# A change to a kernel

A Trainium2 kernel in raw Bass. Each change is traced through the code before it is run; then its result is given, and at the end why.

## The inputs

From the reference program:

~~~python
kernel_name = 'mk_vit_tower_d1_tok_img768_r4_e442e7'
~~~

The reference program's inputs, by name, type and shape:

~~~text
x: float32 [64, 3, 224, 224]
L0_tok_W: float32 [192, 768]
L0_tok_b: float32 [192]
L0_attn_qkv_w: float32 [576, 192]
L0_attn_qkv_b: float32 [576]
L0_attn_ln_g: float32 [192]
L0_attn_ln_b: float32 [192]
L0_ffn_W1: float32 [8, 768, 192]
L0_ffn_b1: float32 [8, 768]
L0_ffn_W2: float32 [8, 192, 768]
L0_ffn_b2: float32 [8, 192]
L0_ffn_Wr1: float32 [192, 192]
L0_ffn_br1: float32 [192]
L0_ffn_Wr2: float32 [8, 192]
L0_ffn_br2: float32 [8]
~~~

## The kernel

This version passes the check below. Parts that the changes do not touch are left out, as marked.

~~~python
from contextlib import ExitStack
import concourse.bass as bass
from concourse import mybir
F32 = mybir.dt.float32
F16 = mybir.dt.float16
BF16 = mybir.dt.bfloat16
U32 = mybir.dt.uint32
I32 = mybir.dt.int32
U16 = mybir.dt.uint16
ALU = mybir.AluOpType
ACT = mybir.ActivationFunctionType
AX = mybir.AxisListType
P = 128
IMAGES = 64
TOKENS = 196
DIM = 192
HI = DIM - P
PATCH_DIM = 768
PCH = PATCH_DIM // P
HEADS = 12
HEAD_DIM = 16
HG = 4
GROUPS = HEADS // HG
ROWS = 2 * HEAD_DIM
HALF = TOKENS // 2
PAIR = 2
PAIRS = IMAGES // PAIR
COLS = PAIR * TOKENS
TILES = PAIR * 2
STEPS = GROUPS * PAIR
ALL_STEPS = PAIRS * STEPS
BETA = 0.2
# ... lines 33 to 38 stand in the diff
W_SCALE = 2.0 ** 10
BODY_PAIRS = 2
BODY_STEPS = BODY_PAIRS * STEPS
BODIES = PAIRS // BODY_PAIRS
DRAIN = 3
EXPERTS = 8
HIDDEN = 768
FCH = HIDDEN // P
# ... lines 47 to 50 left out
T = 512
TJ = T // P
NT = (2 * ROWS_ALL + EXPERTS * (T - 1)) // T
CAP = ROWS_ALL
# ... lines 55 to 57 left out
PACK = 5 * HIDDEN + 2 * FCH * DIM + DIM
# ... lines 59 to 61 left out
MID = 4
GATE_BLOCKS = 3
def wait(eng, sem, value):
    if not isinstance(value, int) or value > 0:
        eng.wait_ge(sem, value)
# ... lines 67 to 71 left out
        self.there = not isinstance(body, int) or 0 <= self.s < ALL_STEPS
# ... lines 73 to 76 left out
        self.first = k % STEPS == 0
        self.before = body + (k // STEPS) // 2
class Pair:
    def __init__(self, body, kk, ahead):
        k = kk // STEPS + ahead
        self.u = body * BODY_PAIRS + k
        self.there = not isinstance(body, int) or 0 <= self.u < PAIRS
        self.q = k % 2
        self.before = body + k // 2
def run_bodies(eng, step):
    step(0, -1)
    for kk in range(BODY_STEPS):
        step(0, kk)
    with eng.Fori(1, BODIES - 1) as body:
        for kk in range(BODY_STEPS):
            step(body, kk)
    for kk in range(BODY_STEPS + DRAIN):
        step(BODIES - 1, kk)
def attention_phase(nc, x_t, w_tok, w_qk_a, w_qk_b, w_v_a, w_v_b, b_tok, b_qk, b_v, ln_cols, row_consts, ident_in,
                    h_dram, att_dram):
    ctx = ExitStack()
    with ctx:
        def sb(name, shape, dt=F32):
            return ctx.enter_context(nc.sbuf_tensor(name, shape, dt))
        def ps(name, shape, dt=F32):
            return ctx.enter_context(nc.psum_tensor(name, shape, dt))
        def sem(name):
            return ctx.enter_context(nc.semaphore(name))
        wtok = sb("wtok", [P, PCH, DIM])
        wtok_h = sb("wtok_h", [P, PCH, DIM], F16)
        wtok_l = sb("wtok_l", [P, PCH, DIM], F16)
        wqk_a = sb("wqk_a", [P, 2 * GROUPS, P])
# ... lines 109 to 125 stand in the diff
        ident = sb("ident", [P, P])
        ident16 = sb("ident16", [P, P], F16)
# ... lines 128 to 141 left out
        xt_a = sb("xt_a", [P, COLS])
        xt_b = sb("xt_b", [P, COLS])
# ... lines 144 to 154 stand in the diff
        row_max = [sb(f"row_max{i}", [HALF, 2, HG]) for i in range(2)]
        max_parts = [sb(f"max_parts{i}", [HALF, 2, P], F16) for i in range(2)]
        probs = [sb(f"probs{i}", [HALF, HG, 2, TOKENS]) for i in range(2)]
# ... lines 158 to 164 left out
        p_bank = [ps(f"p_bank{i}", [P, 512]) for i in range(2)]
# ... lines 166 to 169 left out
        weights_in = sem("weights_in")
        consts_set = sem("consts_set")
# ... lines 172 to 175 left out
        p_ready = [sem(f"p_ready{i}") for i in range(2)]
# ... lines 177 to 186 left out
        x_high = sem("x_high")
        x_split = sem("x_split")
# ... lines 189 to 197 stand in the diff
        max_ready = sem("max_ready")
        max_hi_ready = sem("max_hi_ready")
# ... lines 200 to 202 left out
        t_ready = sem("t_ready")
        probs_ready = sem("probs_ready")
        o_ready = sem("o_ready")
        mixed_ready = sem("mixed_ready")
        back_ready = sem("back_ready")
# ... lines 208 to 244 stand in the diff
                if pr.there:
                    sp.wait_ge(h_ready, 2 * pr.u + 2)
                    sp.dma_start(rows(h_dram, pr), h_buf[:]).then_inc(h_stored, 16)
            def store_att(pr):
                if pr.there:
                    sp.wait_ge(att_ready, (pr.u + 1) * STEPS)
                    sp.dma_start(rows(att_dram, pr), att[pr.q][:]).then_inc(att_stored[pr.q], 16)
            def step(body, kk):
                k = kk % STEPS
                if kk == -1:
# ... lines 255 to 271 stand in the diff
                    store_h(Pair(body, kk, 2))
            run_bodies(sp, step)
            sp.wait_ge(h_stored, 16 * PAIRS)
            for i in range(2):
                sp.wait_ge(att_stored[i], 16 * PAIRS // 2)
        @block.tensor
        def _(pe):
            pe.wait_ge(wtok_split, 2)
# ... lines 280 to 286 stand in the diff
                    out = p_bank[half][0:HALF, c * DIM:(c + 1) * DIM]
                    for f in range(PCH):
                        nc.tensor.matmul(out, x_hi[:, f, tokens], wtok_h[:, f, :], start=(f == 0), stop=False)
                        nc.tensor.matmul(out, x_hi[:, f, tokens], wtok_l[:, f, :], start=False, stop=False)
                        ins = nc.tensor.matmul(out, x_lo[:, f, tokens], wtok_h[:, f, :], start=False,
                                               stop=(f == PCH - 1))
                    if c == 1:
                        ins.then_inc(p_ready[half], 1)
            def claim(pr, n):
                if n < 2:
                    wait(pe, v_ready, PAIR * (pr.u - 1) + n + 1)
# ... lines 298 to 304 stand in the diff
                    if n == 0:
                        pe.wait_ge(xn_ready, pr.u + 1)
                    bank, ready = claim(pr, n)
                    for c in range(TILES):
                        last = nc.tensor.transpose(bank[:, c * HALF:(c + 1) * HALF], xn[:, c, n, :],
                                                   ident[0:HALF, 0:HALF])
                    last.then_inc(ready, 1)
            def project_qk(pr, i):
                if pr.there:
                    if i == 0:
                        pe.wait_ge(x_split, 4 * (pr.u + 1))
                    bank, ready = claim(pr, 2 + i)
                    out = bank[:, 0:COLS]
                    nc.tensor.matmul(out, wqk_ah[:, i, :], x_ah[:], start=True, stop=False)
# ... lines 319 to 329 stand in the diff
                    for c in tiles:
                        t0 = (2 * im + c) * HALF
                        tokens = slice(t0, t0 + HALF)
                        out = p_bank[im][0:HALF, c * DIM:(c + 1) * DIM]
                        nc.tensor.matmul(out, x_ah[:, tokens], wv_ah[:], start=True, stop=False)
# ... lines 335 to 341 stand in the diff
                if st.there:
                    pe.wait_ge(mixed_ready, st.s + 1)
                    pe.wait_ge(max_rows_ready, min(st.s + 3, ALL_STEPS) if isinstance(st.s, int) else st.s + 3)
                    wait(pe, att_ready, st.s)
                    for u in range(2):
                        last = nc.tensor.transpose(m_bank[0:HALF, u * P:(u + 1) * P],
                                                   mixed[st.odd][:, u * HALF:(u + 1) * HALF], ident[:])
                    last.then_inc(back_ready, 1)
# ... lines 350 to 352 left out
            def scores(st, heads):
                if st.there:
                    if st.first and heads[0] == 0:
                        pe.wait_ge(q_stacked, (st.pair + 1) * STACKED)
                        pe.wait_ge(k_stacked, (st.pair + 1) * STACKED)
                    for hh in heads:
                        head = HG * st.group + hh
                        wait(pe, max_ready, HG * st.s + hh - 1)
                        for u in range(2):
                            last = nc.tensor.matmul(s_bank[hh % 2][0:HALF, u, 0:TOKENS],
# ... lines 363 to 365 left out
                        last.then_inc(s_ready, 1)
            def scores_less_max(st, heads):
                if st.there:
                    if heads[0] == 0:
                        pe.wait_ge(max_rows_ready, st.s + 1)
                    for hh in heads:
                        head = HG * st.group + hh
                        wait(pe, probs_ready, HG * st.s + hh - 1)
                        for v in range(2):
                            out = t_bank[hh % 2][0:HALF, v, 0:TOKENS]
                            last = nc.tensor.matmul(out, k_stack[st.q][:, head, head_cols(st, v)],
                                                    q_stack[st.q][:, head, head_cols(st)], start=True, stop=True)
                        last.then_inc(t_ready, 1)
            def mix(st):
                if st.there:
                    pe.wait_ge(probs_ready, HG * (st.s + 1))
                    if st.first:
                        pe.wait_ge(v_ready, PAIR * (st.pair + 1))
                    wait(pe, mixed_ready, st.s)
                    for v in range(2):
                        for hh in range(HG):
                            last = nc.tensor.matmul(o_bank[32 * hh:32 * hh + 32, 0:TOKENS],
                                                    v_buf[st.q][:, 2 * st.image + v, HG * st.group + hh, :],
                                                    probs[st.odd][:, hh, v, :], start=(v == 0), stop=(v == 1))
                    last.then_inc(o_ready, 1)
            def transpose_max(st):
                if st.there:
                    pe.wait_ge(max_parts_ready, st.s + 1)
                    wait(pe, att_ready, st.s - 2)
                    for u in range(2):
                        last = nc.tensor.transpose(max_tr[:, u, 0:HALF], max_parts[st.odd][:, u, :],
                                                   ident16[0:HALF, 0:HALF])
                    last.then_inc(max_tr_ready, 1)
# ... lines 399 to 406 stand in the diff
                    project_v(Pair(body, kk, 1), 0, (0, 1))
                elif k == 4:
                    project_v(Pair(body, kk, 1), 1, (1,))
# ... lines 410 to 428 stand in the diff
                    for half in range(2):
                        for c in range(2):
                            project_patches(pr, half, c)
                    if pr is first:
                        pe.wait_ge(weights_in, 16 * len(LOADS))
                        pe.wait_ge(consts_set, CONSTS)
                    else:
                        project_v(first, 0, (0, 1))
# ... lines 437 to 443 stand in the diff
                if kk == -1:
                    fill_pipeline()
# ... lines 446 to 458 left out
        def _(dve):
            dve.wait_ge(wtok_in, 16)
            nc.vector.tensor_scalar(wtok_h[:], wtok[:], W_SCALE, None, ALU.mult).then_inc(wtok_split, 1)
# ... lines 462 to 464 left out
            def split_patches(pr, tile):
                if pr.there:
                    cols = slice(tile * HALF, (tile + 1) * HALF)
                    dve.wait_ge(x_hi_ready, TILES * pr.u + tile + 1)
                    nc.vector.tensor_tensor(x_lo[:, :, cols], x_buf[pr.q][:, :, cols], x_hi[:, :, cols], ALU.subtract
# ... lines 470 to 475 stand in the diff
            nc.vector.memset(padded[:], 0.0).then_inc(consts_set, 1)
# ... lines 477 to 496 stand in the diff
                        dve.wait_ge(s_ready, HG * st.s + hh + 1)
                        nc.vector.reduce_max(row_max[st.odd][:, :, hh:hh + 1], s_bank[hh % 2][0:HALF, :, 0:TOKENS],
                                             AX.X).then_inc(max_ready, 1)
            def split_maxima(st):
                if st.there:
                    dve.wait_ge(max_ready, HG * (st.s + 1))
                    wait(dve, max_tr_ready, st.s - 1)
                    parts = max_parts[st.odd][:, :, PARTS:STACK].rearrange("p u (h r) -> p u h r", h=HG)
# ... lines 505 to 510 left out
            def normalise(st):
                if st.there:
# ... lines 513 to 516 left out
                    nc.vector.reciprocal(recip[:], back_tr[:, :, :, HEAD_DIM:HEAD_DIM + 1]).then_inc(recip_ready, 1)
# ... lines 518 to 520 left out
                    nc.vector.tensor_tensor(out.rearrange("p u (h d) -> p u h d", h=HG),
                                            back_tr[:, :, :, 0:HEAD_DIM],
                                            recip[:].to_broadcast([HALF, 2, HG, HEAD_DIM]), ALU.mult
# ... lines 524 to 530 stand in the diff
                    h2 = h_buf[:, 2 * half:2 * half + 2, :]
                    nc.vector.scalar_tensor_tensor(
                        h2, p_bank[half][0:HALF, 0:2 * DIM].rearrange("p (c e) -> p c e", c=2), 1.0 / W_SCALE,
                        btok[:].unsqueeze(1).to_broadcast([HALF, 2, DIM]), ALU.mult, ALU.add).then_inc(h_ready, 1)
            def statistics(pr, half):
                if pr.there:
                    dve.wait_ge(h_ready, 2 * pr.u + half + 1)
                    for c in (2 * half, 2 * half + 1):
                        nc.vector.bn_stats(stats[:, c, :], h_buf[:, c, :]).then_inc(stats_ready, 1)
                    if half == 1:
                        dve.wait_ge(stats_ready, TILES * (pr.u + 1))
                        wait(dve, rstd_ready, pr.u)
                        nc.vector.memset(spacer[:], 0.0)
                        for c in range(TILES):
# ... lines 545 to 551 stand in the diff
            def split_low(pr):
                if pr.there:
                    dve.wait_ge(x_high, 2 * (pr.u + 1))
                    nc.vector.tensor_tensor(x_al[:], xt_a[:], x_ah[:], ALU.subtract).then_inc(x_split, 2)
                    nc.vector.tensor_tensor(x_b[HI:P, :], xt_b[HI:P, :], x_b[HI:P, :], ALU.subtract
                                            ).then_inc(x_split, 2)
            def take_v(pr, im):
# ... lines 559 to 578 stand in the diff
                    if pr is second:
# ... lines 580 to 584 left out
                    if pr is second:
                        take_v(first, 0)
                        take_v(first, 1)
# ... lines 588 to 595 stand in the diff
                    fill_pipeline()
                row_maxima(Step(body, kk, 1), (0, 1))
                normalise(Step(body, kk, -2))
                if kk >= 0:
# ... lines 600 to 605 left out
                    elif k == 5:
                        split_low(Pair(body, kk, 2))
# ... lines 608 to 617 stand in the diff
                    elif k == 3:
# ... lines 619 to 624 left out
        def _(act):
            def high_patches(pr, tile):
                if pr.there:
# ... lines 628 to 634 stand in the diff
                high_patches(Pair(0, 0, 0), tile)
            act.wait_ge(weights_in, 16 * len(LOADS))
            for i in range(2):
                for hh in range(HG):
                    nc.scalar.copy(k_stack[i][PARTS:STACK, hh::HG, :],
                                   rowc[PARTS:STACK, 2 + hh:3 + hh].unsqueeze(2).to_broadcast(
                                       [STACK - PARTS, GROUPS, COLS])).then_inc(max_weights_set, 1)
            act.wait_ge(consts_set, CONSTS)
            def exponentials(st, heads):
                if st.there:
                    if heads[0] == 0:
                        wait(act, o_ready, st.s - 1)
                    for hh in heads:
                        act.wait_ge(t_ready, HG * st.s + hh + 1)
                        nc.scalar.activation(probs[st.odd][:, hh], t_bank[hh % 2][0:HALF, :, 0:TOKENS], ACT.Exp
                                             ).then_inc(probs_ready, 1)
            def copy_mixed(st):
                if st.there:
                    act.wait_ge(o_ready, st.s + 1)
                    wait(act, back_ready, st.s - 1)
                    nc.scalar.copy(mixed[st.odd][:], o_bank[:, 0:TOKENS]).then_inc(mixed_ready, 1)
            def copy_max_rows(st):
                if st.there:
                    act.wait_ge(max_tr_ready, st.s + 1)
                    wait(act, t_ready, HG * (st.s - 1))
                    heads = slice(HG * st.group, HG * (st.group + 1))
                    cols = slice(st.image * TOKENS, (st.image + 1) * TOKENS)
                    out = q_stack[st.q][PARTS:STACK, heads, cols].rearrange("p h (u n) -> p h u n", u=2)
                    nc.scalar.copy(out, max_tr[PARTS:STACK, :, 0:HALF].unsqueeze(1)
# ... lines 664 to 670 stand in the diff
            def split_high(pr):
                if pr.there:
                    act.wait_ge(xt_a_ready, pr.u + 1)
                    nc.scalar.copy(x_ah[:], xt_a[:]).then_inc(x_high, 1)
                    act.wait_ge(xt_b_ready, pr.u + 1)
# ... lines 676 to 700 stand in the diff
                    if u == 1:
                        for tile in range(TILES):
# ... lines 703 to 713 stand in the diff
                    fill_pipeline()
# ... lines 715 to 717 left out
                    high_patches(Pair(body, kk, 2), 2 * k)
# ... lines 719 to 743 stand in the diff
            def inverse_deviation(pr):
                if pr.there:
# ... lines 746 to 750 left out
                    nc.gpsimd.tensor_tensor(var_eps[1][:], var_eps[0][:], eps_sq[:], ALU.add).then_inc(var_ready, 1)
# ... lines 752 to 754 left out
            def layernorm(pr):
                if pr.there:
                    pool.wait_ge(h_ready, 2 * (pr.u + 1))
                    nc.gpsimd.tensor_tensor(centred[:], h_buf[:], meanvar[:, :, 0:1].to_broadcast([HALF, TILES, DIM]),
                                            ALU.subtract).then_inc(centred_ready, 1)
# ... lines 760 to 762 left out
                    for n, f0, c0, nf in ((0, 0, 0, P), (1, P, 0, HI), (1, P, HI, HI)):
                        ins = nc.gpsimd.tensor_tensor(xn[:, :, n, c0:c0 + nf], centred[:, :, f0:f0 + nf],
                                                      rstd[:].unsqueeze(2).to_broadcast([HALF, TILES, nf]), ALU.mult)
                    ins.then_inc(xn_ready, 1)
            def split_patches(pr):
                if pr.there:
                    for tile in (2, 3):
                        cols = slice(tile * HALF, (tile + 1) * HALF)
# ... lines 771 to 791 stand in the diff
                    first = Pair(0, 0, 0)
                    split_patches(first)
# ... lines 794 to 813 stand in the diff
            run_bodies(pool, step)
def expert_phase(nc, h_dram, att_dram, w1_a, w1_b, w2, b1, wr1_a, wr1_b, br1, wr2_a, wr2_b, br2, b2, expert_ids,
                 ident_in, packed, slots, total_rows, out):
    ctx = ExitStack()
    with ctx:
        def sb(name, shape, dt=F32):
            return ctx.enter_context(nc.sbuf_tensor(name, shape, dt))
        def ps(name, shape, dt=F32):
            return ctx.enter_context(nc.psum_tensor(name, shape, dt))
        def sem(name):
            return ctx.enter_context(nc.semaphore(name))
# ... lines 825 to 842 left out
        ident = sb("ident2", [P, P])
# ... lines 844 to 847 left out
        before = sb("before", [P, P], BF16)
# ... lines 849 to 933 left out
        consts_set = sem("consts_set2")
# ... lines 935 to 943 left out
        hi_ready = sem("hi_ready2")
        lo_ready = sem("lo_ready2")
# ... lines 946 to 974 left out
        CONSTS = 18
# ... lines 976 to 989 left out
        def _(sp):
# ... lines 991 to 998 left out
            def load_expert(e):
# ... lines 1000 to 1005 left out
                sp.dma_start(stage_m[i][0:HI], w1_b[0:HI, e]).then_inc(stage_in[i], 16)
# ... lines 1007 to 1217 left out
            def take_low(g):
                q = g % 2
                dve.wait_ge(hi_ready, g + 1)
                nc.vector.tensor_tensor(row[g % RING][:, :, DIM:XROW], xn[q][:], row[g % RING][:, :, 0:DIM], ALU.subtract
                                        ).then_inc(lo_ready, 1)
# ... lines 1223 to 1384 left out
            def take_high(g):
                q = g % 2
                act.wait_ge(xn_ready, g + 1)
                wait(act, sent[g % RING], 64 * (g // RING))
                nc.scalar.copy(row[g % RING][:, :, 0:DIM], xn[q][:]).then_inc(hi_ready, 1)
# ... lines 1390 to 1539 left out
    ln_cols = np.stack([g[:P], b[:P], np.tile(g[P:], 2), np.tile(b[P:], 2)], axis=1)
    row_consts = np.zeros((P, 2 + HG), np.float32)
    tilde = np.arange(P) % ROWS >= HEAD_DIM
    row_consts[:, 0] = np.where(tilde, -BETA * SCALE, (1.0 + BETA) * SCALE)
    row_consts[:, 1] = tilde
    for hh in range(HG):
# ... lines 1546 to 1555 left out
        "b_tok": np.tile(np.asarray(L0_tok_b), (HALF, 1)),
        "b_qk": qkv_b[order].T,
        "b_v": np.tile(qkv_b[2 * DIM:], (HALF, 1)),
# ... lines 1559 to 1583 left out
~~~

## The check

Each version is built for the chip and then run in the instruction-level simulator with its race detector on. The run must end, and the outputs must be finite and agree with the reference within bounds. A version can fail by a data race, a semaphore race, a deadlock, NaN or inf, wrong values, a read of memory that it has not written, or a refusal by the build. The simulator fills memory that was never written with NaN and refuses most reads of bytes that still belong to an earlier tile.

## Change 1, to the kernel above

~~~diff
--- before.py
+++ after.py
@@ -33,6 +33,7 @@
 EPS = 1e-5
 SCALE = HEAD_DIM ** -0.5
 PW = TOKENS + 2
+BLOCKS = 3
 PARTS = 3 * ROWS
 STACK = PARTS + 2 * HG
 MAX_SCALE = 64.0
@@ -109,17 +110,19 @@
         wqk_b = sb("wqk_b", [P, 2 * GROUPS, P])
         wv_a = sb("wv_a", [P, DIM])
         wv_b = sb("wv_b", [P, DIM])
-        wqk_ah = sb("wqk_ah", [P, 2 * GROUPS, P], BF16)
-        wqk_al = sb("wqk_al", [P, 2 * GROUPS, P], BF16)
-        wqk_bh = sb("wqk_bh", [P, 2 * GROUPS, P], BF16)
-        wqk_bl = sb("wqk_bl", [HI, 2 * GROUPS, P], BF16)
+        wqk_ah = sb("wqk_ah", [P, BLOCKS, P], BF16)
+        wqk_al = sb("wqk_al", [P, BLOCKS, P], BF16)
+        wqk_bh = sb("wqk_bh", [P, BLOCKS, P], BF16)
+        wqk_bl = sb("wqk_bl", [P, BLOCKS, P], BF16)
         wv_ah = sb("wv_ah", [P, DIM], BF16)
         wv_al = sb("wv_al", [P, DIM], BF16)
         wv_bh = sb("wv_bh", [P, DIM], BF16)
-        wv_bl = sb("wv_bl", [HI, DIM], BF16)
+        wv_bl = sb("wv_bl", [P, DIM], BF16)
         btok = sb("btok", [HALF, DIM])
         bqk = sb("bqk", [P, 2 * GROUPS])
-        bq_scaled = sb("bq_scaled", [P, GROUPS])
+        bqk_scaled = sb("bqk_scaled", [P, BLOCKS])
+        plain_scale = sb("plain_scale", [P, 1])
+        tilde_scale = sb("tilde_scale", [P, 1])
         bv = sb("bv", [HALF, DIM])
         lnc = sb("lnc", [P, 4])
         rowc = sb("rowc", [P, 2 + HG])
@@ -144,11 +147,13 @@
         x_ah = sb("x_ah", [P, COLS], BF16)
         x_al = sb("x_al", [P, COLS], BF16)
         x_b = sb("x_b", [P, COLS], BF16)
-        padded = sb("padded", [P, 2 * GROUPS * PAIR, PW])
-        beside = sb("beside", [P, 2 * GROUPS * PAIR, TOKENS])
-        qk = sb("qk", [P, 2 * GROUPS * PAIR, TOKENS])
-        qk_hi = sb("qk_hi", [P, 2 * GROUPS * PAIR, TOKENS], F16)
-        qk_lo = sb("qk_lo", [P, 2 * GROUPS * PAIR, TOKENS], F16)
+        padded = sb("padded", [P, BLOCKS * PAIR, PW])
+        beside = sb("beside", [P, BLOCKS * PAIR, TOKENS])
+        tilde = sb("tilde", [P, BLOCKS * PAIR, TOKENS])
+        plain_hi = sb("plain_hi", [P, BLOCKS * PAIR, TOKENS], F16)
+        plain_lo = sb("plain_lo", [P, BLOCKS * PAIR, TOKENS], F16)
+        tilde_hi = sb("tilde_hi", [P, BLOCKS * PAIR, TOKENS], F16)
+        tilde_lo = sb("tilde_lo", [P, BLOCKS * PAIR, TOKENS], F16)
         q_stack = [sb(f"q_stack{i}", [STACK, HEADS, PAIR * TOKENS], F16) for i in range(2)]
         k_stack = [sb(f"k_stack{i}", [STACK, HEADS, PAIR * TOKENS], F16) for i in range(2)]
         v_buf = [sb(f"v_buf{i}", [HALF, TILES, HEADS, 32]) for i in range(2)]
@@ -189,9 +194,11 @@
         v_ready = sem("v_ready")
         padded_ready = sem("padded_ready")
         beside_ready = sem("beside_ready")
-        qk_ready = sem("qk_ready")
-        hi_ready = sem("hi_ready")
-        lo_ready = sem("lo_ready")
+        tilde_ready = sem("tilde_ready")
+        plain_hi_ready = sem("plain_hi_ready")
+        tilde_hi_ready = sem("tilde_hi_ready")
+        plain_lo_ready = sem("plain_lo_ready")
+        tilde_lo_ready = sem("tilde_lo_ready")
         q_stacked = sem("q_stacked")
         k_stacked = sem("k_stacked")
         s_ready = sem("s_ready")
@@ -208,37 +215,47 @@
         recip_ready = sem("recip_ready")
         att_ready = sem("att_ready")
         att_stored = [sem(f"att_stored{i}") for i in range(2)]
-        LOADS = [(wqk_a, w_qk_a), (wqk_b, w_qk_b), (wv_a, w_v_a), (wv_b, w_v_b), (btok, b_tok),
-                 (bqk, b_qk), (bv, b_v), (lnc, ln_cols), (rowc, row_consts), (ident, ident_in)]
-        STACKED = 16 * 3 * HG
-        USES = 6
-        def patch_uses(u):
-            return 1 if isinstance(u, int) and u == 0 else USES * u
-        def v_uses(u):
-            return USES * PAIRS if isinstance(u, int) and u == PAIRS - 1 else USES * u + USES + 1
-        CONSTS = 10 + 2 + 8
+        LOADS = [(wqk_a[:], w_qk_a), (wqk_b[:], w_qk_b), (wv_a[:], w_v_a), (wv_b[:], w_v_b), (btok[:], b_tok),
+                 (bv[:], b_v), (lnc[:], ln_cols), (rowc[:], row_consts), (ident[:], ident_in)]
+        for which in range(2):
+            for hh in range(HG):
+                at = which * HI + hh * HEAD_DIM
+                LOADS.append((bqk[at:at + HEAD_DIM], b_qk[hh * ROWS:hh * ROWS + HEAD_DIM]))
+        STACKED = 16 * 3 * HG * 2
+        USES = (5, 4)
+        def patch_uses(u, b):
+            return 1 if isinstance(u, int) and u == 0 else USES[b] * u
+        def v_uses(u, b):
+            return USES[b] * PAIRS if isinstance(u, int) and u == PAIRS - 1 else USES[b] * u + USES[b] + 1
+        SCALES = 4
+        CONSTS = SCALES + 12 + 3 + 4
         block = ctx.enter_context(nc.Block())
         @block.sync
         def _(sp):
             def load_x(pr):
                 if pr.there:
                     if not isinstance(pr.u, int) or pr.u >= 2:
-                        sp.wait_ge(p_ready[1], patch_uses(pr.u - 2))
+                        sp.wait_ge(p_ready[1], patch_uses(pr.u - 2, 1))
                     sp.dma_start(x_buf[pr.q][:], x_t[bass.ds(pr.u, 1)].rearrange("o p c n -> (o p) c n")
                                  ).then_inc(x_in[pr.q], 16)
-            def stack(pr, which):
-                if pr.there:
-                    dst = (q_stack, k_stack)[which][pr.q]
-                    tiles = slice(which * GROUPS * PAIR, (which + 1) * GROUPS * PAIR)
-                    for part, ready, blocks in ((qk_hi, hi_ready, ((0, 2), (0, 1))[which]),
-                                                (qk_lo, lo_ready, ((1,), (2,))[which])):
-                        sp.wait_ge(ready, 2 * pr.u + which + 1)
-                        for r in blocks:
-                            for hh in range(HG):
-                                sp.dma_start(dst[32 * r:32 * r + 32, hh::HG, :],
-                                             part[32 * hh:32 * hh + 32, tiles, :].rearrange(
-                                                 "p (g i) n -> p g (i n)", i=PAIR)
-                                             ).then_inc((q_stacked, k_stacked)[which], 16)
+            def stack(pr, part, ready, uses, half):
+                if pr.there:
+                    sp.wait_ge(ready, pr.u + 1)
+                    for which, r in uses:
+                        dst = (q_stack, k_stack)[which][pr.q]
+                        for hh in range(HG):
+                            at = which * HI + hh * HEAD_DIM
+                            sp.dma_start(dst[32 * r + half * HEAD_DIM:32 * r + (half + 1) * HEAD_DIM, hh::HG, :],
+                                         part[at:at + HEAD_DIM].rearrange("p (g i) n -> p g (i n)", i=PAIR)
+                                         ).then_inc((q_stacked, k_stacked)[which], 16)
+            HIGH_USES = ((0, 0), (0, 2), (1, 0), (1, 1))
+            LOW_USES = ((0, 1), (1, 2))
+            def stack_plain(pr):
+                stack(pr, plain_hi, plain_hi_ready, HIGH_USES, 0)
+                stack(pr, plain_lo, plain_lo_ready, LOW_USES, 0)
+            def stack_tilde(pr):
+                stack(pr, tilde_hi, tilde_hi_ready, HIGH_USES, 1)
+                stack(pr, tilde_lo, tilde_lo_ready, LOW_USES, 1)
             def rows(dram, pr):
                 return dram[bass.ds(pr.u, 1)].rearrange("o c p e -> p (o c) e")
             def store_h(pr):
@@ -255,17 +272,17 @@
                     sp.dma_start(wtok[:], w_tok).then_inc(wtok_in, 16)
                     load_x(Pair(0, 0, 0))
                     for dst, src in LOADS:
-                        sp.dma_start(dst[:], src).then_inc(weights_in, 16)
+                        sp.dma_start(dst, src).then_inc(weights_in, 16)
                     load_x(Pair(0, 0, 1))
                     store_h(Pair(0, 0, 0))
-                    stack(Pair(0, 0, 0), 0)
-                    stack(Pair(0, 0, 0), 1)
+                    stack_plain(Pair(0, 0, 0))
+                    stack_tilde(Pair(0, 0, 0))
                     store_h(Pair(0, 0, 1))
                 elif k == 0:
                     load_x(Pair(body, kk, 2))
                 elif k == 1:
-                    stack(Pair(body, kk, 1), 0)
-                    stack(Pair(body, kk, 1), 1)
+                    stack_plain(Pair(body, kk, 1))
+                    stack_tilde(Pair(body, kk, 1))
                 elif k == 2:
                     store_att(Pair(body, kk, -1))
                 elif k == 4:
@@ -280,7 +297,7 @@
             def project_patches(pr, half, c):
                 if pr.there:
                     if c == 0:
-                        wait(pe, padded_ready, 2 * GROUPS * (pr.u - 1) + 5 + half)
+                        wait(pe, padded_ready, BLOCKS * (pr.u - 1) + (3, 2)[half])
                     tile = 2 * half + c
                     pe.wait_ge(x_lo_ready[half], 2 * pr.u + c + 1)
                     tokens = slice(tile * HALF, (tile + 1) * HALF)
@@ -298,7 +315,7 @@
                 elif n < 4:
                     pe.wait_ge((xt_a_ready, xt_b_ready)[n - 2], pr.u + 1)
                 else:
-                    pe.wait_ge(padded_ready, 2 * GROUPS * pr.u + n - 3)
+                    pe.wait_ge(padded_ready, BLOCKS * pr.u + n - 3)
                 return p_bank[n % 2], p_ready[n % 2]
             def transpose_xn(pr, n):
                 if pr.there:
@@ -319,11 +336,11 @@
                     nc.tensor.matmul(out, wqk_ah[:, i, :], x_al[:], start=False, stop=False)
                     nc.tensor.matmul(out, wqk_al[:, i, :], x_ah[:], start=False, stop=False)
                     nc.tensor.matmul(out, wqk_bh[:, i, :], x_b[:], start=False, stop=False)
-                    nc.tensor.matmul(out, wqk_bl[:, i, :], x_b[0:HI, :], start=False, stop=True).then_inc(ready, 1)
+                    nc.tensor.matmul(out, wqk_bl[:, i, :], x_b[:], start=False, stop=True).then_inc(ready, 1)
             def project_v(pr, im, tiles):
                 if pr.there and tiles[0] == 0:
                     if isinstance(pr.u, int) and pr.u == PAIRS - 1:
-                        pe.wait_ge(padded_ready, 2 * GROUPS * pr.u + 5 + im)
+                        pe.wait_ge(padded_ready, BLOCKS * pr.u + (3, 2)[im])
                     else:
                         pe.wait_ge(h_ready, 2 * (pr.u + 1) + im + 1)
                 if pr.there:
@@ -335,7 +352,7 @@
                         nc.tensor.matmul(out, x_ah[:, tokens], wv_al[:], start=False, stop=False)
                         nc.tensor.matmul(out, x_al[:, tokens], wv_ah[:], start=False, stop=False)
                         nc.tensor.matmul(out, x_b[:, tokens], wv_bh[:], start=False, stop=False)
-                        last = nc.tensor.matmul(out, x_b[0:HI, tokens], wv_bl[:], start=False, stop=True)
+                        last = nc.tensor.matmul(out, x_b[:, tokens], wv_bl[:], start=False, stop=True)
                     if c == 1:
                         last.then_inc(p_ready[im], 1)
             def transpose_back(st):
@@ -399,8 +416,7 @@
             def before_max(body, kk):
                 k = kk % STEPS
                 if k == 0:
-                    project_qk(Pair(body, kk, 1), 3)
-                    project_qk(Pair(body, kk, 1), 4)
+                    project_qk(Pair(body, kk, 1), 2)
                 elif k in (1, 2):
                     project_patches(Pair(body, kk, 2), k - 1, 0)
                 elif k == 3:
@@ -410,19 +426,16 @@
                     transpose_xn(Pair(body, kk, 2), 0)
                 elif k == 5:
                     project_qk(Pair(body, kk, 2), 0)
-                    project_qk(Pair(body, kk, 2), 1)
             def after_max(body, kk):
                 k = kk % STEPS
-                if k == 0:
-                    project_qk(Pair(body, kk, 1), 5)
-                elif k in (1, 2):
+                if k in (1, 2):
                     project_patches(Pair(body, kk, 2), k - 1, 1)
                 elif k == 3:
                     project_v(Pair(body, kk, 1), 1, (0,))
                 elif k == 4:
                     transpose_xn(Pair(body, kk, 2), 1)
                 elif k == 5:
-                    project_qk(Pair(body, kk, 2), 2)
+                    project_qk(Pair(body, kk, 2), 1)
             def fill_pipeline():
                 first, second = Pair(0, 0, 0), Pair(0, 0, 1)
                 for pr in (first, second):
@@ -437,7 +450,7 @@
                         project_v(first, 1, (0, 1))
                     transpose_xn(pr, 0)
                     transpose_xn(pr, 1)
-                    for i in range(2 * GROUPS if pr is first else GROUPS):
+                    for i in range(BLOCKS if pr is first else BLOCKS - 1):
                         project_qk(pr, i)
                 pe.wait_ge(max_weights_set, 2 * HG)
             def step(body, kk):
@@ -470,6 +483,10 @@
                                             ).then_inc(x_lo_ready[0], 1)
             for tile in range(2):
                 split_patches(Pair(0, 0, 0), tile)
+            nc.vector.memset(plain_scale[0:HI], (1.0 + BETA) * SCALE).then_inc(consts_set, 1)
+            nc.vector.memset(plain_scale[HI:P], 1.0).then_inc(consts_set, 1)
+            nc.vector.memset(tilde_scale[0:HI], -BETA / (1.0 + BETA)).then_inc(consts_set, 1)
+            nc.vector.memset(tilde_scale[HI:P], 1.0).then_inc(consts_set, 1)
             for i in range(2):
                 nc.vector.memset(v_buf[i][:], 0.0).then_inc(consts_set, 1)
                 nc.vector.memset(max_parts[i][:], 0.0).then_inc(consts_set, 1)
@@ -477,20 +494,36 @@
             nc.vector.memset(minus_half[:], -0.5).then_inc(consts_set, 1)
             nc.vector.memset(one_eps[:], 1.0 + EPS).then_inc(consts_set, 1)
             nc.vector.memset(eps_sq[:], EPS * EPS).then_inc(consts_set, 1)
-            dve.wait_ge(consts_set, 8)
+            nc.vector.memset(wqk_bl[HI:P], 0.0).then_inc(consts_set, 1)
+            nc.vector.memset(wv_bl[HI:P], 0.0).then_inc(consts_set, 1)
+            dve.wait_ge(consts_set, SCALES + 10)
             for i in range(2):
                 nc.vector.memset(v_buf[i][:, :, :, HEAD_DIM:HEAD_DIM + 1], 1.0).then_inc(consts_set, 1)
             dve.wait_ge(weights_in, 16 * len(LOADS))
-            nc.vector.tensor_scalar(bq_scaled[:], bqk[:, 0:GROUPS], rowc[:, 0:1], None, ALU.mult
+            nc.vector.tensor_scalar(bqk_scaled[0:HI], bqk[0:HI, 0:GROUPS], plain_scale[0:HI, 0:1], None, ALU.mult
                                     ).then_inc(consts_set, 1)
+            nc.vector.tensor_copy(bqk_scaled[HI:P], bqk[HI:P, GROUPS:2 * GROUPS]).then_inc(consts_set, 1)
             nc.vector.tensor_copy(ident16[:], ident[:]).then_inc(consts_set, 1)
-            parts = ((wqk_a, wqk_ah, wqk_al, P), (wqk_b, wqk_bh, wqk_bl, HI), (wv_a, wv_ah, wv_al, P),
-                     (wv_b, wv_bh, wv_bl, HI))
-            for whole, high, low, n in parts:
-                nc.vector.tensor_copy(high[:], whole[:]).then_inc(consts_set, 1)
+            def single(w):
+                return w.rearrange("p (s g) (h r d) -> p s g h r d", s=2, h=HG, r=2)[:, :, :, :, 0, :]
+            def blocks(w):
+                return w.rearrange("p g (s h d) -> p s g h d", s=2, h=HG)
+            for whole, high in ((wqk_a, wqk_ah), (wqk_b, wqk_bh)):
+                for which in range(2):
+                    for g in range(GROUPS):
+                        ins = nc.vector.tensor_copy(blocks(high[:])[:, which, g], single(whole[:])[:, which, g])
+                ins.then_inc(consts_set, 1)
+            nc.vector.tensor_copy(wv_ah[:], wv_a[:]).then_inc(consts_set, 1)
+            nc.vector.tensor_copy(wv_bh[:], wv_b[:]).then_inc(consts_set, 1)
             dve.wait_ge(consts_set, CONSTS - 4)
-            for whole, high, low, n in parts:
-                nc.vector.tensor_tensor(low[:], whole[0:n], high[0:n], ALU.subtract).then_inc(consts_set, 1)
+            for whole, high, low, n in ((wqk_a, wqk_ah, wqk_al, P), (wqk_b, wqk_bh, wqk_bl, HI)):
+                for which in range(2):
+                    for g in range(GROUPS):
+                        ins = nc.vector.tensor_tensor(blocks(low[0:n])[:, which, g], single(whole[0:n])[:, which, g],
+                                                      blocks(high[0:n])[:, which, g], ALU.subtract)
+                ins.then_inc(consts_set, 1)
+            nc.vector.tensor_tensor(wv_al[:], wv_a[:], wv_ah[:], ALU.subtract).then_inc(consts_set, 1)
+            nc.vector.tensor_tensor(wv_bl[0:HI], wv_b[0:HI], wv_bh[0:HI], ALU.subtract).then_inc(consts_set, 1)
             def row_maxima(st, heads):
                 if st.there:
                     for hh in heads:
@@ -524,7 +557,7 @@
                                             ).then_inc(att_ready, 1)
             def take_h(pr, half):
                 if pr.there:
-                    dve.wait_ge(p_ready[half], patch_uses(pr.u))
+                    dve.wait_ge(p_ready[half], patch_uses(pr.u, half))
                     if half == 0:
                         wait(dve, h_stored, 16 * pr.u)
                         wait(dve, xn_ready, pr.u)
@@ -545,7 +578,7 @@
                             nc.vector.bn_aggr(meanvar[:, c, :], stats[:, c, :]).then_inc(meanvar_ready, 1)
             def take_xt_a(pr):
                 if pr.there:
-                    dve.wait_ge(p_ready[0], USES * pr.u + 2)
+                    dve.wait_ge(p_ready[0], USES[0] * pr.u + 2)
                     wait(dve, x_split, 4 * pr.u)
                     nc.vector.tensor_scalar(xt_a[:], p_bank[0][:, 0:COLS], lnc[:, 0:1], lnc[:, 1:2], ALU.mult, ALU.add
                                             ).then_inc(xt_a_ready, 1)
@@ -559,20 +592,26 @@
                 if pr.there:
                     if im == 0:
                         wait(dve, o_ready, STEPS * (pr.u - 1))
-                    dve.wait_ge(p_ready[im], v_uses(pr.u))
+                    dve.wait_ge(p_ready[im], v_uses(pr.u, im))
                     out = v_buf[pr.q][:, 2 * im:2 * im + 2, :, 0:HEAD_DIM]
                     nc.vector.tensor_tensor(
                         out, p_bank[im][0:HALF, 0:2 * DIM].rearrange("p (c h d) -> p c h d", c=2, h=HEADS),
                         bv[:].rearrange("p (h d) -> p h d", h=HEADS).unsqueeze(1)
                         .to_broadcast([HALF, 2, HEADS, HEAD_DIM]), ALU.add).then_inc(v_ready, 1)
-            def add_tilde(pr, which):
-                if pr.there:
-                    tiles = slice(which * GROUPS * PAIR, (which + 1) * GROUPS * PAIR)
-                    dve.wait_ge(beside_ready, 2 * pr.u + which + 1)
-                    wait(dve, lo_ready, 2 * pr.u + which - 1)
-                    nc.vector.scalar_tensor_tensor(qk[:, tiles, :], beside[:, tiles, :], rowc[:, 1:2],
-                                                   padded[:, tiles, 1:TOKENS + 1], ALU.mult, ALU.add
-                                                   ).then_inc(qk_ready, 1)
+            def add_tilde(pr):
+                if pr.there:
+                    dve.wait_ge(beside_ready, pr.u + 1)
+                    wait(dve, tilde_hi_ready, pr.u)
+                    nc.vector.tensor_tensor(tilde[:], beside[:], padded[:, :, 1:TOKENS + 1], ALU.add
+                                            ).then_inc(tilde_ready, 1)
+            def take_low_tilde(pr):
+                if pr.there:
+                    wait(dve, t_ready, HG * STEPS * (pr.u - 1))
+                    dve.wait_ge(tilde_hi_ready, pr.u + 1)
+                    wait(dve, q_stacked, STACKED * pr.u)
+                    wait(dve, k_stacked, STACKED * pr.u)
+                    nc.vector.scalar_tensor_tensor(tilde_lo[:], tilde[:], tilde_scale[:, 0:1], tilde_hi[:], ALU.mult,
+                                                   ALU.subtract).then_inc(tilde_lo_ready, 1)
             def fill_pipeline():
                 first, second = Pair(0, 0, 0), Pair(0, 0, 1)
                 for pr in (first, second):
@@ -588,8 +627,8 @@
                     take_xt_a(pr)
                     split_low(pr)
                     if pr is first:
-                        add_tilde(pr, 0)
-                        add_tilde(pr, 1)
+                        add_tilde(pr)
+                        take_low_tilde(pr)
             def step(body, kk):
                 k = kk % STEPS
                 if kk == -1:
@@ -608,10 +647,11 @@
                 row_maxima(Step(body, kk, 1), (2, 3))
                 split_maxima(Step(body, kk, 1))
                 if kk >= 0:
-                    if k in (0, 1):
-                        add_tilde(Pair(body, kk, 1), k)
-                        if k == 0:
-                            split_patches(Pair(body, kk, 2), 0)
+                    if k == 0:
+                        add_tilde(Pair(body, kk, 1))
+                        split_patches(Pair(body, kk, 2), 0)
+                    elif k == 1:
+                        take_low_tilde(Pair(body, kk, 1))
                     elif k == 2:
                         statistics(Pair(body, kk, 2), 0)
                         take_h(Pair(body, kk, 2), 1)
@@ -628,7 +668,7 @@
                     if tile == 0:
                         act.wait_ge(x_in[pr.q], 16 * (pr.before + 1))
                     if not isinstance(pr.u, int) or pr.u > 0:
-                        act.wait_ge(p_ready[tile // 2], patch_uses(pr.u - 1))
+                        act.wait_ge(p_ready[tile // 2], patch_uses(pr.u - 1, tile // 2))
                     cols = slice(tile * HALF, (tile + 1) * HALF)
                     nc.scalar.copy(x_hi[:, :, cols], x_buf[pr.q][:, :, cols]).then_inc(x_hi_ready, 1)
             for tile in range(TILES):
@@ -664,7 +704,7 @@
                                    .to_broadcast([STACK - PARTS, HG, 2, HALF])).then_inc(max_rows_ready, 1)
             def take_xt_b(pr):
                 if pr.there:
-                    act.wait_ge(p_ready[1], USES * pr.u + 2)
+                    act.wait_ge(p_ready[1], USES[1] * pr.u + 2)
                     wait(act, x_split, 4 * pr.u)
                     nc.scalar.activation(xt_b[:], p_bank[1][:, 0:COLS], ACT.Identity, bias=lnc[:, 3:4],
                                          scale=lnc[:, 2:3]).then_inc(xt_b_ready, 1)
@@ -676,25 +716,31 @@
                     nc.scalar.copy(x_b[:], xt_b[:]).then_inc(x_high, 1)
             def take_qk(pr, i):
                 if pr.there:
-                    which, n = i // GROUPS, 2 + i
-                    if i % GROUPS == 0:
-                        wait(act, qk_ready, 2 * pr.u + which - 1)
-                    act.wait_ge(p_ready[n % 2], USES * pr.u + 2 + n // 2)
+                    b = i % 2
+                    if i == 0:
+                        wait(act, tilde_ready, pr.u)
+                        wait(act, plain_lo_ready, pr.u)
+                    act.wait_ge(p_ready[b], USES[b] * pr.u + 3 + i // 2)
                     out = padded[:, PAIR * i:PAIR * (i + 1), 1:TOKENS + 1]
-                    src = p_bank[n % 2][:, 0:COLS].rearrange("p (i n) -> p i n", i=PAIR)
-                    if which == 0:
-                        ins = nc.scalar.activation(out, src, ACT.Identity, bias=bq_scaled[:, i:i + 1],
-                                                   scale=rowc[:, 0:1])
-                    else:
-                        ins = nc.scalar.activation(out, src, ACT.Identity, bias=bqk[:, i:i + 1])
-                    ins.then_inc(padded_ready, 1)
-            def take_high(pr, which):
-                if pr.there:
-                    tiles = slice(which * GROUPS * PAIR, (which + 1) * GROUPS * PAIR)
+                    src = p_bank[b][:, 0:COLS].rearrange("p (i n) -> p i n", i=PAIR)
+                    nc.scalar.activation(out, src, ACT.Identity, bias=bqk_scaled[:, i:i + 1],
+                                         scale=plain_scale[:, 0:1]).then_inc(padded_ready, 1)
+            def take_high_plain(pr):
+                if pr.there:
                     wait(act, t_ready, HG * STEPS * (pr.u - 1))
-                    act.wait_ge(qk_ready, 2 * pr.u + which + 1)
-                    wait(act, (q_stacked, k_stacked)[which], STACKED * pr.u)
-                    nc.scalar.copy(qk_hi[:, tiles, :], qk[:, tiles, :]).then_inc(hi_ready, 1)
+                    act.wait_ge(padded_ready, BLOCKS * (pr.u + 1))
+                    wait(act, q_stacked, STACKED * pr.u)
+                    wait(act, k_stacked, STACKED * pr.u)
+                    nc.scalar.copy(plain_hi[:], padded[:, :, 1:TOKENS + 1]).then_inc(plain_hi_ready, 1)
+            def take_high_tilde(pr):
+                if pr.there:
+                    wait(act, t_ready, HG * STEPS * (pr.u - 1))
+                    act.wait_ge(tilde_ready, pr.u + 1)
+                    wait(act, tilde_lo_ready, pr.u)
+                    wait(act, q_stacked, STACKED * pr.u)
+                    wait(act, k_stacked, STACKED * pr.u)
+                    nc.scalar.activation(tilde_hi[:], tilde[:], ACT.Identity, scale=tilde_scale[:, 0:1]
+                                         ).then_inc(tilde_hi_ready, 1)
             def fill_pipeline():
                 for u in range(2):
                     pr = Pair(0, 0, u)
@@ -703,11 +749,11 @@
                             high_patches(pr, tile)
                     take_xt_b(pr)
                     split_high(pr)
-                    for i in range((2 - u) * GROUPS):
+                    for i in range(BLOCKS - u):
                         take_qk(pr, i)
                     if u == 0:
-                        take_high(pr, 0)
-                        take_high(pr, 1)
+                        take_high_plain(pr)
+                        take_high_tilde(pr)
             def step(body, kk):
                 k = kk % STEPS
                 if kk == -1:
@@ -719,25 +765,22 @@
                 exponentials(Step(body, kk, 0), (2, 3))
                 if kk >= 0:
                     if k == 0:
-                        take_qk(Pair(body, kk, 1), 3)
-                        take_qk(Pair(body, kk, 1), 4)
-                    elif k == 2:
-                        take_high(Pair(body, kk, 1), 1)
+                        take_qk(Pair(body, kk, 1), 2)
+                    elif k == 1:
+                        take_high_tilde(Pair(body, kk, 1))
                     elif k == 5:
                         take_qk(Pair(body, kk, 2), 0)
-                        take_qk(Pair(body, kk, 2), 1)
                 copy_max_rows(Step(body, kk, 1))
                 if kk >= 0:
                     if k == 0:
-                        take_qk(Pair(body, kk, 1), 5)
-                        take_high(Pair(body, kk, 1), 0)
+                        take_high_plain(Pair(body, kk, 1))
                     if k < 2:
                         high_patches(Pair(body, kk, 2), 2 * k + 1)
                     elif k == 4:
                         take_xt_b(Pair(body, kk, 2))
                         split_high(Pair(body, kk, 2))
                     elif k == 5:
-                        take_qk(Pair(body, kk, 2), 2)
+                        take_qk(Pair(body, kk, 2), 1)
             run_bodies(act, step)
         @block.gpsimd
         def _(pool):
@@ -771,21 +814,20 @@
                         pool.wait_ge(x_hi_ready, TILES * pr.u + tile + 1)
                         nc.gpsimd.tensor_tensor(x_lo[:, :, cols], x_buf[pr.q][:, :, cols], x_hi[:, :, cols],
                                                 ALU.subtract).then_inc(x_lo_ready[1], 1)
-            def add_beside(pr, which):
-                if pr.there:
-                    tiles = slice(which * GROUPS * PAIR, (which + 1) * GROUPS * PAIR)
-                    pool.wait_ge(padded_ready, 2 * GROUPS * pr.u + GROUPS * (which + 1))
-                    wait(pool, qk_ready, 2 * pr.u + which - 1)
-                    nc.gpsimd.tensor_tensor(beside[:, tiles, :], padded[:, tiles, 0:TOKENS], padded[:, tiles, 2:PW],
-                                            ALU.add).then_inc(beside_ready, 1)
-            def take_low(pr, which):
-                if pr.there:
-                    tiles = slice(which * GROUPS * PAIR, (which + 1) * GROUPS * PAIR)
+            def add_beside(pr):
+                if pr.there:
+                    pool.wait_ge(padded_ready, BLOCKS * (pr.u + 1))
+                    wait(pool, tilde_ready, pr.u)
+                    nc.gpsimd.tensor_tensor(beside[:], padded[:, :, 0:TOKENS], padded[:, :, 2:PW], ALU.add
+                                            ).then_inc(beside_ready, 1)
+            def take_low_plain(pr):
+                if pr.there:
                     wait(pool, t_ready, HG * STEPS * (pr.u - 1))
-                    pool.wait_ge(hi_ready, 2 * pr.u + which + 1)
-                    wait(pool, (q_stacked, k_stacked)[which], STACKED * pr.u)
-                    nc.gpsimd.tensor_tensor(qk_lo[:, tiles, :], qk[:, tiles, :], qk_hi[:, tiles, :], ALU.subtract
-                                            ).then_inc(lo_ready, 1)
+                    pool.wait_ge(plain_hi_ready, pr.u + 1)
+                    wait(pool, q_stacked, STACKED * pr.u)
+                    wait(pool, k_stacked, STACKED * pr.u)
+                    nc.gpsimd.tensor_tensor(plain_lo[:], padded[:, :, 1:TOKENS + 1], plain_hi[:], ALU.subtract
+                                            ).then_inc(plain_lo_ready, 1)
             def step(body, kk):
                 k = kk % STEPS
                 if kk == -1:
@@ -794,20 +836,16 @@
                     pool.wait_ge(consts_set, CONSTS)
                     inverse_deviation(first)
                     layernorm(first)
-                    add_beside(first, 0)
-                    add_beside(first, 1)
-                    take_low(first, 0)
-                    take_low(first, 1)
+                    add_beside(first)
+                    take_low_plain(first)
                     split_patches(Pair(0, 0, 1))
                     inverse_deviation(Pair(0, 0, 1))
                     layernorm(Pair(0, 0, 1))
                 elif k == 0:
-                    add_beside(Pair(body, kk, 1), 0)
-                    add_beside(Pair(body, kk, 1), 1)
-                    take_low(Pair(body, kk, 1), 0)
+                    add_beside(Pair(body, kk, 1))
+                    take_low_plain(Pair(body, kk, 1))
                 elif k == 1:
                     split_patches(Pair(body, kk, 2))
-                    take_low(Pair(body, kk, 1), 1)
                 elif k == 3:
                     inverse_deviation(Pair(body, kk, 2))
                     layernorm(Pair(body, kk, 2))
~~~

### Trace

1. Hunks in order.
   - `BLOCKS = 3` is added.
   - The split weights become `[P, BLOCKS, P]`, and `wqk_bl` and `wv_bl` grow to 128 partitions. `bqk_scaled`, `plain_scale` and `tilde_scale` are new.
   - `padded` and `beside` halve. `qk`, `qk_hi`, `qk_lo` become `tilde`, `plain_hi/lo`, `tilde_hi/lo`, with five new semaphores.
   - `LOADS`, `STACKED`, `USES`, `SCALES` and `CONSTS` change, and SP's `stack` is rewritten.
   - PE: `padded_ready` thresholds, full-height low matmuls, three projections per pair.
   - DVE: scale memsets, zero memsets, gathered weight splits, waits on `consts_set`, `add_tilde`, `take_low_tilde`.
   - ACT: `take_qk`, `take_high_plain`, `take_high_tilde`.
   - Pool: `add_beside`, `take_low_plain`.

2. Buffer sizes. The blocks fall from 6 to 3. `padded` goes from 12 to 6 rows of 198 floats, and `beside` halves too. The old `qk` trio held 12*196*(4+2+2) bytes; the new five hold 6*196*(4+2+2+2+2). The net is a reduction, so no space sum is needed.

3. Loads. `LOADS` has 9 whole entries and 8 slices of `bqk`, 17 in all. Every consumer waits `16 * len(LOADS)` = 272. The slices cover partitions 0..63 and 64..127 in sixteens, so each `bqk` row that `bqk_scaled` reads is written. This closes.

4. Bank uses. Bank 0 serves patches, transpose 0, qk 0, qk 2 and v, which is 5. Bank 1 serves patches, transpose 1, qk 1 and v, which is 4. For pair 0, bank 0 counts patches 1, transpose 2, qk 3 and 4; then pair 1's patches 5 and pair 0's v 6.
   - `patch_uses(1, 0)` = 5, `v_uses(0, 0)` = 6, and `take_xt_a` for u=1 waits 7.
   - `take_qk` for i=0, u=1 waits 5+3 = 8, and for i=2 it waits 9.
   - On bank 1, u=1: patches 4, v of pair 0 at 5, transpose 6, qk1 at 4+3 = 7.
   - For u=31, v is use 160 = 5*32 on bank 0 and 128 on bank 1.

   All thresholds match.

5. Could PE overwrite a bank still being read? Patches wait `BLOCKS * (pr.u - 1) + (3, 2)[half]`: half 0 needs qk 2 taken (third increment), half 1 needs qk 1 (second). `claim` with n=4 waits `3u + 1`, the read of qk 0. `project_v` on the last pair waits 3u+3 or 3u+2. These are the right readers.

6. Do the full-height low matmuls read unwritten rows? `nc.vector.memset(wqk_bl[HI:P], 0.0)` and the same for `wv_bl` write the upper halves, and zero weights against finite `x_b` rows add nothing. The bytes have a writer.

7. Stack counts. `HIGH_USES` gives q two blocks and k two, `LOW_USES` one each; three blocks, four heads and two halves give 24 DMAs per destination, 384 = `STACKED`. `take_high_plain` waits both stacked counts at `STACKED * pr.u` before overwriting `plain_hi`, and `take_low_plain`, `take_high_tilde` and `take_low_tilde` do likewise. `padded` is rewritten only after `tilde_ready` and `plain_lo_ready` reach u. These close.

8. Formula and circular waits. Queries are scaled by (1+B)*SCALE in `padded`; `tilde_scale` -B/(1+B) yields -B*SCALE, and keys use 1, so the algebra holds. At k=0 ACT takes qk 2, Pool adds the neighbours and DVE adds the tilde; at k=1 ACT rounds and DVE subtracts after `split_maxima`. No cycle shows.

9. Now the count on `consts_set`. The old kernel issues 8 memsets, 2 `v_buf` ones, `bq_scaled`, `ident16`, 4 high copies and 4 low subtractions: 20 = 10+2+8. Its wait at `CONSTS - 4` = 16 therefore includes the four high copies. The printed lines account for every old increment.

10. The new count.
   - Four scale memsets: 1..4.
   - Four `v_buf`/`max_parts` memsets, `padded`, `minus_half`, `one_eps`, `eps_sq`: 5..12.
   - Two zero memsets: 13, 14. `dve.wait_ge(consts_set, SCALES + 10)` = 14 is right.
   - Two `v_buf` ones: 15, 16.
   - Two `bqk_scaled` writes and `ident16`: 17..19.
   - `ins.then_inc(consts_set, 1)`, inside the outer loop over `wqk_a` and `wqk_b`: 20, 21.
   - `wv_ah`, `wv_bh`: 22, 23.
   - Low subtractions: 24..27.

   The total is 27, but `CONSTS = SCALES + 12 + 3 + 4` = 23.

11. What does `dve.wait_ge(consts_set, CONSTS - 4)` then guarantee? It waits for 19, met by `ident16`, before any high copy's increment. The next instructions compute `low = whole - high`, reading `wqk_ah`, `wqk_bh`, `wv_ah`, `wv_bh` that DVE has just been told to write. No other wait stands between these copies and the subtractions. The Trainium skill's Vector engine page says that the drain does not make a same-engine read-after-write safe and that a semaphore is wanted; it also records one intervening operation hiding the stale read in a measurement, which is timing and not an ordering. The high weights and their reads are thus unordered by any semaphore.

12. The other users wait for `CONSTS` = 23: PE before its first projections, ACT and Pool at their starts. That value arrives when `wv_bh` is copied, with `wqk_al`, `wqk_bl`, `wv_al` and `wv_bl` outstanding at 24..27. PE's first qk matmul also waits `x_split`, which DVE raises much later in its queue, so stale low weights there are less likely. The wait nevertheless no longer names the low writes.

13. Would it be a semaphore race instead? All increments of `consts_set` come from DVE in one order, so no wait can be met by competing increments. It is not a deadlock either, since 27 exceeds every threshold. The four uncovered read-after-write pairs on DVE occur on every schedule, in setup, before any output. The forecast is a data race on the high weight buffers.

Verdict before the run: it fails with a data race (chance of passing: 6 in 100).

### Result

The version failed with a data race.

~~~text
RaceCondition: Single-core race (core 0)
READ(wqk_ah) without proper synchronization with prior op WRITE(wqk_ah) which is DVE instruction #24, but this READ is only synchronized with DVE instructions through #23.
Prior Instruction I-3077 : DVE TensorCopy out=[dt.bfloat16@wqk_ah_set:[[384, 128], [1, 64]]] in=[dt.float32@wqk_a_set:[[768, 128], [32, 4], [1, 16]]] 
Current Instruction I-3092 : DVE TensorTensor wait:S[consts_set]>=19 out=[dt.bfloat16@wqk_al_set:[[384, 128], [1, 64]]] in=[dt.float32@wqk_a_set:[[768, 128], [32, 4], [1, 16]], dt.bfloat16@wqk_ah_set:[[384, 128], [1, 64]]] op=AluOpType.subtract 
~~~

## Trying a fix

Steps 10 and 11 found it: `CONSTS` is 23 where the lines raise 27. The message's `consts_set>=19` is `CONSTS - 4`, so the subtraction I-3092 is ordered only through DVE #23, before copy #24 (I-3077) of `wqk_ah`. One sum repairs every user.

~~~diff
--- before.py
+++ after.py
@@ -229,5 +229,5 @@
             return USES[b] * PAIRS if isinstance(u, int) and u == PAIRS - 1 else USES[b] * u + USES[b] + 1
         SCALES = 4
-        CONSTS = SCALES + 12 + 3 + 4
+        CONSTS = SCALES + 12 + 3 + 4 + 4
         block = ctx.enter_context(nc.Block())
         @block.sync
~~~

`CONSTS - 4` becomes 23, the increment of the `wv_bh` copy, which follows every high copy on DVE; PE, ACT and Pool then wait for 27, the last low subtraction. DVE reaches 27 without needing those engines beyond the loads and patch splits, so no deadlock arises. No buffer grows. The risk left is a fault in the pipeline that the setup race hid; the recounted bank uses, stack counts and reuse waits hold. Chance of passing: 88 in 100.

The patched version passed the check.

The run confirms the recount: with 27, the race is gone and no second fault shows; it was not run on a chip. The patch cures the fault. The waits now stand behind the copies and subtractions that they were meant to cover, and nothing of the change is given up. The check also accepts one increment on the last of six gathered copies as covering the five before it on DVE.

## Why change 1 failed

The deciding rule is that a read must be ordered behind the earlier write, even on one engine: the Trainium skill's Vector engine page denies that DRAIN makes a same-engine read-after-write safe. Before the change, the 16 of 20 that `CONSTS - 4` named included the four high copies, so the same line protected them.

On a chip harm is unlikely: that page reports that one intervening DVE op removed the stale read, and here several lie between each pair.

The trace in hindsight. Steps 10 and 11 decided it.

Step 12 is false in "ACT and Pool at their starts". ACT first runs `high_patches` and the `k_stack` copies, and Pool first runs `split_patches(first)`. Its "PE before its first projections" is also false: `project_patches` for the first pair precedes the wait.

The low-weight doubt of step 12 is not settled by the message, which stops at the first pair, but the printed code settles it. PE's first `project_qk` waits for `x_split`, which DVE raises in `split_low`, behind all the low subtractions in its queue, and `project_v(first, ...)` comes later on PE. The reads of the low weights were therefore ordered even with 23, and in the patched version the 27 covers those writes as well. Steps 3, 4 and 7 recount correctly: 272, 160 and 128, and 384. No step rested on unprinted lines for the finding.

To carry over. When a change adds or regroups setup instructions that increment one counting semaphore, recount every increment in issue order and check which instruction each derived threshold, such as `CONSTS - 4`, now lands on.
